# A change to a kernel

A Trainium2 kernel in raw Bass. Each change is traced through the code before it is run; then its result is given, and at the end why.

## The inputs

From the reference program:

~~~python
kernel_name = 'mk_gnn_preln_d4_gnn_r32_33dd9b'
~~~

The reference program's inputs, by name, type and shape:

~~~text
x: float32 [3125, 64]
src: int32 [103125]
dst: int32 [103125]
edge_attr_16: float32 [103125, 16]
edge_attr_32: float32 [103125, 32]
L0_gnn_W_l: float32 [64, 64]
L0_gnn_b_l: float32 [64]
L0_gnn_W_r: float32 [64, 64]
L0_gnn_W_e: float32 [16, 64]
L0_gnn_b_e: float32 [64]
L1_gnn_W: float32 [64, 64]
L1_gnn_b: float32 [64]
L2_gnn_weights: float32 [3, 64, 64]
L3_gnn_W_f: float32 [160, 64]
L3_gnn_b_f: float32 [64]
L3_gnn_W_s: float32 [160, 64]
L3_gnn_b_s: float32 [64]
L3_gnn_gamma: float32 [64]
L3_gnn_beta: float32 [64]
~~~

## The kernel

This version passes the check below. Parts that the changes do not touch are left out, as marked.

~~~python
import concourse.bass as bass
from concourse import mybir
from concourse.bass import ds
from contextlib import ExitStack
N_NODES = 3125
FEAT = 64
N_EDGES = 103125
P = 128
TILES = -(-N_NODES // P)
NPAD = TILES * P
LAST = N_NODES - (TILES - 1) * P
CHUNKS = -(-N_EDGES // (8 * P)) * 8
PAIRS = CHUNKS // 2
PAIRS_PER_ROW = 4
PAIR_ROWS = PAIRS // PAIRS_PER_ROW
QUADS = CHUNKS // 4
EDGE_F = 32
EDGE_D = 16
LAYERS = 5
# ... lines 20 to 25 stand in the diff
    f32, bf16, i32, i16 = mybir.dt.float32, mybir.dt.bfloat16, mybir.dt.int32, mybir.dt.int16
    ALU, ACT, AX = mybir.AluOpType, mybir.ActivationFunctionType, mybir.AxisListType
    table_p = nc.dram_tensor("table_p", [NPAD, 2 * FEAT], f32, kind="Internal").ap()
    table_q = nc.dram_tensor("table_q", [NPAD, 2 * FEAT], f32, kind="Internal").ap()
    with ExitStack() as ctx:
        def sb(name, shape, dt):
            return ctx.enter_context(nc.sbuf_tensor(name, shape, dt))
        def sem(name):
            return ctx.enter_context(nc.semaphore(name))
        adj = sb("adj", [P, TILES * NPAD], bf16)
        arena = sb("arena", [P, ARENA], bf16)
        A3 = adj[:, :].rearrange("p (k d) -> p k d", k=TILES)
        def views(base, wanted, limit):
            found, at = {}, 0
            for name, words, dt in wanted:
                v = base[:, at:at + 2 * words]
                found[name] = v if dt == bf16 else v.bitcast(dt)
# ... lines 43 to 57 stand in the diff
        xs, hs, ts = (L[k].rearrange("p (t f) -> p t f", f=FEAT) for k in ("x", "h", "t"))
        y12 = L["y12"].rearrange("p (t f) -> p t f", f=2 * FEAT)
        y3 = L["y3"].rearrange("p (t f) -> p t f", f=66)
        t12 = L["t12"].rearrange("p (s n) -> p s n", s=2)
        t3 = L["t3"].rearrange("p (s n) -> p s n", s=2)
        SLOTS = 8
        M = views(adj, [("node_iota", NPAD // 2, i16), ("srcf", CHUNKS, f32), ("src_i", CHUNKS, i32),
                        ("dst_i", CHUNKS, i32), ("oh", SLOTS * NPAD // 2, bf16), ("e_t", 2 * 512, f32),
                        ("gp", 2 * 512, f32), ("gq", 2 * 512, f32), ("z", 2 * 512, f32),
                        ("en", 2 * 256, f32), ("ab", 2 * 256, f32), ("ln", 2 * 256, f32),
                        ("hm", 2 * 256, f32), ("m1", 256, bf16), ("m2", 256, bf16), ("m3", 256, bf16),
                        ("msg", TILES * FEAT, f32), ("pq", 2 * 256, f32), ("zeros", 256, bf16),
# ... lines 70 to 82 stand in the diff
        wlast = sb("wlast", [ECAT, FEAT], f32)
        wpq = sb("wpq", [FEAT, 4 * FEAT], f32)
        bpq = sb("bpq", [1, 4 * FEAT], f32)
# ... lines 86 to 114 stand in the diff
        s_cat = sem("s_cat"); s_catT = sem("s_catT"); s_catS = sem("s_catS"); s_catO = sem("s_catO")
        s_catU = sem("s_catU")
        s_pq = [sem(f"s_pq{b}") for b in range(2)]; s_io3 = sem("s_io3"); s_idx3 = sem("s_idx3"); s_in3 = sem("s_in3")
        s_et = [sem(f"s_et{b}") for b in range(2)]; s_g = [sem(f"s_g{b}") for b in range(2)]
        s_z = sem("s_z"); s_add1 = sem("s_add1"); s_add = sem("s_add"); s_en = sem("s_en"); s_ab = sem("s_ab")
        s_e2 = sem("s_e2"); s_ln = sem("s_ln"); s_one = sem("s_one"); s_rcp = sem("s_rcp"); s_mx = sem("s_mx")
        s_hm = sem("s_hm"); s_m1 = sem("s_m1"); s_r1 = sem("s_r1"); s_m2 = sem("s_m2"); s_m3 = sem("s_m3")
        s_oh3 = sem("s_oh3"); s_sc = sem("s_sc"); s_now = sem("s_now"); s_go = sem("s_go"); s_z3 = sem("s_z3");
# ... lines 123 to 132 stand in the diff
                                   skip_runtime_bounds_check_because="a tile's pairs end at its last pair")
            return ds(c, 1)
        n_weights = 0
        @block.sync
        def _(sp):
            nonlocal n_weights
            sp.dma_start(S["dst_i"], dst_cols).then_inc(s_in, 16)
# ... lines 140 to 151 stand in the diff
            for l, w in enumerate(w_list):
                moves += [(w12[0:64, l, 0:64], w), (w12[64:128, l, 0:64], w), (w3[0:64, l, 0:64], w)]
            moves += [(wroot[:, :], sage_wr), (wlast[0:16, :], sage_we), (wlast[16:17, :], sage_be),
                      (wlast[17:18, :], sage_bl)]
# ... lines 156 to 158 left out
                          (bpq[:, 128 + 64 * k:128 + 64 * (k + 1)], b_row),
                          (wedge[:, 64 * k:64 * (k + 1)], w[128:160, :])]
            for k, v in enumerate((gcn_b, gamma, beta)):
                moves.append((vecs[:, k, :], v.rearrange("o f -> (o f)").partition_broadcast(P)))
# ... lines 163 to 170 stand in the diff
                b = t % 2
                v = M["pq"][:, 256 * b:256 * (b + 1)]
                sp.dma_start(table_p[P * t:P * (t + 1), :], v[:, 0:128]).then_inc(s_pq[b], 16)
                sp.dma_start(table_q[P * t:P * (t + 1), :], v[:, 128:256]).then_inc(s_pq[b], 16)
            sp.dma_start(M["src_i"], src_cols).then_inc(s_in3, 16)
            sp.dma_start(M["dst_i"], dst_cols).then_inc(s_in3, 16)
            with sp.Fori(0, QUADS // 2) as i:
                for b in range(2):
                    sp.wait_ge(s_z, 2 * i + b + 1)
                    sp.dma_start(M["e_t"][0:EDGE_F, 512 * b:512 * (b + 1)],
                                 e32t[:, ds(i * 1024 + 512 * b, 512)]).then_inc(s_et[b], 16)
            sp.wait_ge(s_fin, 1)
            full = (TILES - 1) * P
            sp.dma_start(out[0:full, :].rearrange("(t p) f -> p t f", p=P), xs[:, 0:TILES - 1, :]).then_inc(s_out, 16)
            sp.dma_start(out[full:N_NODES, :], xs[0:LAST, TILES - 1, :]).then_inc(s_out, 16)
            sp.wait_ge(s_out, 32)
# ... lines 187 to 207 stand in the diff
            pool.wait_ge(s_idx3, 1)
            for b in range(2):
                pool.wait_ge(s_pq[b], 32 * ((TILES + 1 - b) // 2))
            with pool.Fori(0, QUADS // 2) as i:
                for b in range(2):
                    pool.wait_ge(s_add, 2 * i + b + 1)
                    now = M["now"][:, 8 * b:8 * b + 8]
                    g.tensor_copy(now[:, 0:4], M["src_i"][:, ds(i * 8 + 4 * b, 4)])
                    g.tensor_copy(now[:, 4:8], M["dst_i"][:, ds(i * 8 + 4 * b, 4)]).then_inc(s_now, 1)
                    pool.wait_ge(s_now, 2 * i + b + 1)
                    pool.sem_inc(s_go, 1)
                    for c in range(4):
                        o = 512 * b + 128 * c
                        g.indirect_dma_start(out=M["gp"][:, o:o + 128], out_offset=None, in_=table_p,
                                             in_offset=bass.IndirectOffsetOnAxis(ap=now[:, c:c + 1], axis=0)
                                             ).then_inc(s_g[b], 16)
                        g.indirect_dma_start(out=M["gq"][:, o:o + 128], out_offset=None, in_=table_q,
                                             in_offset=bass.IndirectOffsetOnAxis(ap=now[:, 4 + c:5 + c], axis=0)
                                             ).then_inc(s_g[b], 16)
        @block.vector
        def _(v):
            dve = nc.vector
            chain = [0]
            def link(ins):
                chain[0] += 1
                ins.then_inc(s_ch, 1)
                v.wait_ge(s_ch, chain[0])
            dve.memset(w12[:], 0.0)
            dve.memset(bpq[:], 0.0)
# ... lines 237 to 332 stand in the diff
            wide = [P, TILES, FEAT]
            def over(s):
                return s.unsqueeze(2).broadcast_to(wide)
            n_std = [0]
            def layernorm_relu():
                link(dve.tensor_reduce(stat[:, 0, :], xs, AX.X, ALU.add))
                link(dve.tensor_scalar(stat[:, 0, :], stat[:, 0, :], -1.0 / FEAT, None, ALU.mult))
                link(dve.tensor_tensor(hs, xs, over(stat[:, 0, :]), ALU.add))
                link(dve.tensor_tensor(ts, hs, hs, ALU.mult))
                link(dve.tensor_reduce(stat[:, 1, :], ts, AX.X, ALU.add))
                dve.tensor_scalar(stat[:, 1, :], stat[:, 1, :], 1.0 / FEAT, 1e-5, ALU.mult, ALU.add).then_inc(s_var, 1)
                n_std[0] += 1
                v.wait_ge(s_std, n_std[0])
                link(dve.reciprocal(stat[:, 2, :], stat[:, 2, :]))
                link(dve.tensor_tensor(hs, hs, over(stat[:, 2, :]), ALU.mult))
                link(dve.tensor_scalar(hs, hs, 0.0, None, ALU.max))
            def split_y(y, l):
                link(dve.tensor_copy(y12[:, :, 0:FEAT], y))
                link(dve.tensor_tensor(ts, y, y12[:, :, 0:FEAT], ALU.subtract))
                link(dve.tensor_copy(y12[:, :, FEAT:2 * FEAT], ts))
                dve.tensor_tensor(y3[:, :, 0:FEAT], ts, y12[:, :, FEAT:2 * FEAT], ALU.subtract).then_inc(s_y, 1)
            link(dve.memset(y3[:, :, FEAT:FEAT + 2], 1.0))
            ps3 = [bank(2), bank(3)]
            po = [bank(4), bank(5)]
            for l in range(LAYERS):
# ... lines 358 to 361 left out
                elif l == 1:
                    link(dve.tensor_tensor(ts, hs, over(scale[:, 1, :]), ALU.mult))
# ... lines 364 to 368 left out
                for g in range(GROUPS):
# ... lines 370 to 377 left out
                    tt = slice(4 * g, 4 * g + n)
# ... lines 379 to 383 left out
                    dve.tensor_tensor(ts[:, tt, :], o[:, 0:n, 0:FEAT], sc.unsqueeze(2).broadcast_to([P, n, FEAT]),
                                      ALU.mult).then_inc(s_used, 1)
                v.wait_ge(s_used, GROUPS * (l + 1) + 2)
                if l == 0:
                    v.wait_ge(s_e16, 16 * TILES)
                    dve.tensor_tensor(ecat[:, :, 0:EDGE_D], ecat[:, :, 0:EDGE_D],
                                      ecat[:, :, EDGE_D:EDGE_D + 1].broadcast_to([P, TILES, EDGE_D]),
                                      ALU.mult).then_inc(s_cat, 1)
                    d24 = adj[:, 0:(TILES - 1) * (NPAD + P)].rearrange("p (k d) -> p k d", k=TILES - 1)[:, :, 0:P]
                    link(dve.tensor_tensor(d24, d24, ident16[:, :].unsqueeze(1).broadcast_to([P, TILES - 1, P]), ALU.add))
                    dl = A3[:, TILES - 1, NPAD - P:NPAD]
                    link(dve.tensor_tensor(dl, dl, ident16[:, :], ALU.add))
                    link(dve.tensor_scalar(scale[:, 2, :], cnt[:, :], 1.0, None, ALU.add))
                    link(dve.reciprocal(scale[:, 2, :], scale[:, 2, :]))
                    dve.tensor_copy(stat[:, 1, :], scale[:, 2, :]).then_inc(s_var, 1)
# ... lines 399 to 402 left out
                    for g in range(GROUPS):
                        n = min(4, TILES - 4 * g)
                        v.wait_ge(s_catO, g + 1)
                        dve.tensor_tensor(xs[:, 4 * g:4 * g + n, :], xs[:, 4 * g:4 * g + n, :],
                                          bank(0, FEAT * n).rearrange("p (t f) -> p t f", f=FEAT),
                                          ALU.add).then_inc(s_catU, 1)
                    v.wait_ge(s_catU, GROUPS)
                elif l == 1:
                    link(dve.tensor_tensor(xs, xs, ts, ALU.add))
                    link(dve.tensor_tensor(xs, xs, vecs[:, 0:1, :].broadcast_to(wide), ALU.add))
                elif l == 4:
                    link(dve.tensor_tensor(xs, xs, ts, ALU.add))
            layernorm_relu()
            v.sem_inc(s_cat, 1)
            for t in range(TILES):
# ... lines 418 to 421 left out
                dve.tensor_copy(M["pq"][:, 256 * b:256 * (b + 1)], bank(b, 256)).then_inc(s_catU, 1)
            v.wait_ge(s_in3, 32)
            v.wait_ge(s_io3, 1)
            link(dve.tensor_copy(M["srcf"], M["src_i"]))
            link(dve.memset(M["zeros"], 0.0))
            link(dve.tensor_scalar(M["dst_i"], M["dst_i"], float(N_NODES - 1), None, ALU.min))
            dve.tensor_scalar(M["src_i"], M["src_i"], float(N_NODES - 1), None, ALU.min).then_inc(s_idx3, 1)
            v.sem_inc(s_add, 2)
            v.wait_ge(s_idx3, 1)
            with v.Fori(0, QUADS // 2) as i:
                for b in range(2):
                    q = i * 2 + b
                    def half(name, lo=0, n=256):
                        return M[name][:, n * b + lo:n * b + lo + n]
                    def one_hot(c):
                        slot = 4 * b + c
                        v.wait_ge(s_sc, i * 8 + (4 * b + c + 1))
                        dve.tensor_scalar(M["oh"][:, slot * NPAD:(slot + 1) * NPAD], M["node_iota"],
                                          M["srcf"][:, ds(i * 8 + 4 * b + c, 1)], None,
                                          ALU.is_equal).then_inc(s_oh3, 1)
# ... lines 442 to 444 left out
                    dve.tensor_tensor(zb, M["gp"][:, 512 * b:512 * (b + 1)], bank(4 + b), ALU.add).then_inc(s_add1, 1)
                    v.wait_ge(s_add1, q + 1)
                    dve.tensor_tensor(zb, zb, M["gq"][:, 512 * b:512 * (b + 1)], ALU.add).then_inc(s_add, 1)
# ... lines 448 to 452 left out
                    dve.tensor_scalar(en, en, 1.0, None, ALU.add).then_inc(s_one, 1)
                    v.wait_ge(s_ln, q + 1)
                    dve.scalar_tensor_tensor(ln, z3[:, :, FEAT:P], 0.0, ln, ALU.max, ALU.add).then_inc(s_mx, 1)
# ... lines 456 to 459 left out
                    dve.tensor_tensor(hm, en, ln, ALU.mult).then_inc(s_hm, 1)
# ... lines 461 to 464 left out
                    v.wait_ge(s_m1, q + 1)
                    dve.tensor_tensor(half("hm"), half("hm"), m1, ALU.subtract).then_inc(s_r1, 1)
                    one_hot(3)
                    v.wait_ge(s_m2, q + 1)
                    dve.tensor_tensor(m3, half("hm"), m2, ALU.subtract).then_inc(s_m3, 1)
            link(dve.tensor_tensor(xs, xs, hs, ALU.add))
            v.wait_ge(s_tile, TILES + 1)
            msg = M["msg"].rearrange("p (t f) -> p t f", f=FEAT)
            dve.tensor_copy(M["msg"], ps[:, 0:TILES * FEAT]).then_inc(s_msg, 1)
            v.wait_ge(s_sum, 1)
            link(dve.tensor_scalar(bn[:, 0, :], bank(6, FEAT), -1.0 / N_NODES, None, ALU.mult))
            link(dve.tensor_tensor(msg, msg, bn[:, 0:1, :].broadcast_to(wide), ALU.add))
            dve.tensor_tensor(ts, msg, msg, ALU.mult).then_inc(s_sq, 1)
            v.wait_ge(s_sqs, 1)
            dve.tensor_scalar(bn[:, 1, :], bank(7, FEAT), 1.0 / N_NODES, 1e-5, ALU.mult, ALU.add).then_inc(s_bnv, 1)
            v.wait_ge(s_bns, 1)
            link(dve.reciprocal(bn[:, 2, :], bn[:, 2, :]))
            link(dve.tensor_tensor(bn[:, 2, :], bn[:, 2, :], vecs[:, 1, :], ALU.mult))
            link(dve.tensor_tensor(msg, msg, bn[:, 2:3, :].broadcast_to(wide), ALU.mult))
            link(dve.tensor_tensor(msg, msg, vecs[:, 2:3, :].broadcast_to(wide), ALU.add))
            dve.tensor_tensor(xs, xs, msg, ALU.add).then_inc(s_fin, 1)
        @block.scalar
# ... lines 487 to 498 stand in the diff
                act.wait_ge(s_var, n_var[0])
                a.activation(stat[:, 2, :], stat[:, 1, :], ACT.Sqrt).then_inc(s_std, 1)
            def cat_group(at, with_last):
# ... lines 502 to 504 left out
                if with_last:
                    a.copy(t3[0:ECAT, b, 0:P * n], bank(7)[0:ECAT, 0:P * n])
                a.copy(t12[0:FEAT, b, 0:P * n], bank(6)[0:FEAT, 0:P * n]).then_inc(s_catS, 1)
            for l in range(LAYERS):
                if l < 3:
                    root()
                for g in range(GROUPS):
# ... lines 512 to 516 left out
                    a.copy(t12[:, b, 0:P * n], bank(b, P * n)).then_inc(s_t12, 1)
# ... lines 518 to 525 left out
            with act.Fori(0, QUADS // 2) as i:
                for b in range(2):
# ... lines 528 to 540 left out
                    a.copy(M["m1"][:, 256 * b:256 * (b + 1)], M["hm"][:, 256 * b:256 * (b + 1)]).then_inc(s_m1, 1)
                    act.wait_ge(s_r1, q + 1)
                    a.copy(M["m2"][:, 256 * b:256 * (b + 1)], M["hm"][:, 256 * b:256 * (b + 1)]).then_inc(s_m2, 1)
            act.wait_ge(s_bnv, 1)
            a.activation(bn[:, 2, :], bn[:, 1, :], ACT.Sqrt).then_inc(s_bns, 1)
        @block.tensor
        def _(pe):
# ... lines 548 to 586 stand in the diff
                if G >= 2:
                    pe.wait_ge(s_t12, G - 1)
                    pe.wait_ge(s_t3, G - 1)
                for k in range(TILES):
                    mm(bank(b, n), y12[:, k, :], A3[:, k, 512 * g:512 * g + n], start=(k == 0), stop=(k == TILES - 1))
                for k in range(TILES):
                    last = mm(bank(2 + b)[0:65, 0:n], y3[:, k, 0:65], A3[:, k, 512 * g:512 * g + n],
                              start=(k == 0), stop=(k == TILES - 1))
                last.then_inc(s_agg, 1)
            def project(l, g):
# ... lines 597 to 601 left out
                for i in range(min(4, TILES - 4 * g)):
                    o = ps[:, 512 * (4 + b) + P * i:512 * (4 + b) + P * i + 65]
                    mm(o, t12[:, b, P * i:P * (i + 1)], w12[:, l, :], start=True, stop=False)
                    last = mm(o, t3[0:65, b, P * i:P * (i + 1)], w3[:, l, :], start=False, stop=True)
                last.then_inc(s_proj, 1)
            def cat_group(at, with_last):
                g = at % GROUPS
                n = min(4, TILES - 4 * g)
                for i in range(n):
                    last = nc.tensor.transpose(bank(6)[0:FEAT, P * i:P * (i + 1)], hs[:, 4 * g + i, :], ident[:, :])
                    if with_last:
                        last = nc.tensor.transpose(bank(7)[0:ECAT, P * i:P * (i + 1)], ecat[:, 4 * g + i, :], ident[:, :])
                last.then_inc(s_catT, 1)
                pe.wait_ge(s_catS, at + 1)
            pe.wait_ge(s_w, 16 * n_weights)
            pe.sem_inc(s_used, 2)
            for l in range(LAYERS):
# ... lines 619 to 626 left out
                if l == 0:
                    pe.wait_ge(s_cat, 1)
                    for g in range(GROUPS):
# ... lines 630 to 633 left out
                        for i in range(n):
                            o = bank(0)[:, FEAT * i:FEAT * (i + 1)]
                            mm(o, t12[0:FEAT, b, P * i:P * (i + 1)], wroot[:, :], start=True, stop=False)
                            last = mm(o, t3[0:ECAT, b, P * i:P * (i + 1)], wlast[:, :], start=False, stop=True)
                        last.then_inc(s_catO, 1)
            pe.wait_ge(s_cat, 2)
            for g in range(GROUPS):
                b, n = g % 2, min(4, TILES - 4 * g)
                cat_group(GROUPS + g, False)
                for i in range(n):
# ... lines 644 to 646 left out
                    o = bank(t % 2, 4 * FEAT)
                    mm(o, t12[0:FEAT, b, P * i:P * (i + 1)], wpq[:, :], start=True, stop=False)
                    mm(o, ones[0:1, :], bpq[:, :], start=False, stop=True).then_inc(s_catO, 1)
# ... lines 650 to 653 left out
            pe.sem_inc(s_z, 2)
            pe.sem_inc(s_sc, SLOTS)
            def attributes(q, b, trips):
                pe.wait_ge(s_et[b], trips * 16 + 16)
                pe.wait_ge(s_add, q + 1)
                for c in range(4):
                    last = mm(ps[:, 512 * (4 + b) + P * c:512 * (4 + b) + P * (c + 1)],
                              M["e_t"][0:EDGE_F, 512 * b + P * c:512 * b + P * (c + 1)], wedge[:, :],
                              start=True, stop=True)
                last.then_inc(s_z, 1)
            def scatter(q, b):
                pe.wait_ge(s_m3, q + 1)
                for c in range(4):
                    pe.wait_ge(s_oh3, q * 4 + (c + 1))
                    row0 = (4 * b + c) * NPAD
                    for k in range(TILES):
                        for part in ("m1", "m2", "m3"):
                            last = mm(ps[:, FEAT * k:FEAT * (k + 1)], M["oh"][:, row0 + P * k:row0 + P * (k + 1)],
                                      M[part][:, 256 * b + FEAT * c:256 * b + FEAT * (c + 1)], start=False, stop=False)
                    last.then_inc(s_sc, 1)
# ... lines 674 to 682 left out
            for k in range(4):
                last = mm(ps[:, 512 * k:512 * k + 1], M["zeros"][:, 0:P], M["zeros"][:, 0:1], start=False, stop=True)
            last.then_inc(s_tile, 1)
            msg = M["msg"].rearrange("p (t f) -> p t f", f=FEAT)
            pe.wait_ge(s_msg, 1)
            for t in range(TILES):
                last = mm(bank(6, FEAT), ones[:, :], msg[:, t, :], start=(t == 0), stop=(t == TILES - 1))
            last.then_inc(s_sum, 1)
            pe.wait_ge(s_sq, 1)
            for t in range(TILES):
                rows = P if t < TILES - 1 else LAST
                last = mm(bank(7, FEAT), ones[0:rows, :], ts[0:rows, t, :], start=(t == 0), stop=(t == TILES - 1))
            last.then_inc(s_sqs, 1)
def kernel(x, src, dst, edge_attr_16, edge_attr_32, L0_gnn_W_l, L0_gnn_b_l, L0_gnn_W_r, L0_gnn_W_e, L0_gnn_b_e,
# ... lines 697 to 707 left out
    dst_rows = padded(dst, CHUNKS * P, PAD).reshape(CHUNKS, P)
    row = lambda a: np.asarray(a).reshape(1, FEAT)
# ... lines 710 to 728 left out
~~~

## The check

Each version is built for the chip and then run in the instruction-level simulator with its race detector on. The run must end, and the outputs must be finite and agree with the reference within bounds. A version can fail by a data race, a semaphore race, a deadlock, NaN or inf, wrong values, a read of memory that it has not written, or a refusal by the build. The simulator fills memory that was never written with NaN and refuses most reads of bytes that still belong to an earlier tile.

## Change 1, to the kernel above

~~~diff
--- before.py
+++ after.py
@@ -20,6 +20,9 @@
 GROUPS = -(-TILES // 4)
 ECAT = EDGE_D + 2
 PAD = 4095
+WIN = 32
+WINDOWS = NPAD // WIN
+MOV = TILES * WIN
 ARENA = 18600
 def gnn_program(nc, x, src_cols, dst_cols, dst_rows, e16, e32t, sage_wl, sage_bl, sage_wr, sage_we,
                 sage_be, gcn_w, gcn_b, mean_wt, wf, bf_, ws, bs_, gamma, beta, out):
@@ -43,15 +46,22 @@
                 at += 2 * words
             assert at <= limit, at
             return found
-        B = views(arena, [("node_iota", NPAD // 2, i16), ("srcf", CHUNKS, f32), ("dstf", CHUNKS, f32),
-                          ("oh_src", NPAD, bf16), ("oh_dst", P, bf16), ("later", CHUNKS, f32),
-                          ("flag_ids", CHUNKS * 3 // 2, bf16), ("zeros", 256, bf16)], ARENA)
-        oh_src = B["oh_src"].rearrange("p (s n) -> p s n", s=2)
-        oh_dst = B["oh_dst"].rearrange("p (s n) -> p s n", s=2)
-        flag_ids = B["flag_ids"].rearrange("p (c k) -> p c k", k=3)
-        S = views(adj, [("src_i", CHUNKS, i32), ("dst_i", CHUNKS, i32), ("drow", 2 * 512, i32),
-                        ("ids_i", CHUNKS * 3, i32), ("ids", CHUNKS * 3 // 2, bf16), ("junk", P, bf16),
-                        ("pair_dst", PAIRS_PER_ROW * 256, i32)], TILES * NPAD)
+        B = views(arena, [("iota", MOV // 2, i16), ("key_lo", CHUNKS, f32), ("key_mv", CHUNKS, f32),
+                          ("oh_lo", P, bf16), ("oh_mv", MOV, bf16), ("tmp_i", P, i32), ("bounds", 8, f32),
+                          ("row", 5 * WINDOWS, f32), ("wgrid", 3 * WINDOWS, f32)], ARENA)
+        tmp_i, bounds = B["tmp_i"], B["bounds"]
+        row = B["row"][0:1, :].rearrange("p (k w) -> p k w", k=5)
+        wgrid = B["wgrid"].rearrange("p (k w) -> p k w", k=3)
+        oh_lo = B["oh_lo"].rearrange("p (s n) -> p s n", s=2)
+        oh_mv = B["oh_mv"].rearrange("p (s n) -> p s n", s=2)
+        S = views(adj, [("src_i", CHUNKS, i32), ("dst_i", CHUNKS, i32), ("ka", CHUNKS, i32), ("kb", CHUNKS, i32),
+                        ("pair_dst", PAIRS_PER_ROW * 256, i32), ("dlo", CHUNKS, f32), ("dhi", CHUNKS, i32),
+                        ("oh_dhi", CHUNKS * TILES // 2, bf16), ("oh_dlo", 8 * P // 2, bf16),
+                        ("seen", PAIRS * TILES // 2, bf16), ("seen_at", PAIRS * TILES, f32),
+                        ("rows", TILES * 256, i32), ("pair_no", PAIRS, i32), ("edge_no", 256, i32),
+                        ("node_no", TILES, i32), ("tile_no", TILES, i32), ("win_i", 3 * WINDOWS, i32),
+                        ("hit", PAIRS_PER_ROW * 2 * WINDOWS, f32)], TILES * NPAD)
+        hit = S["hit"].rearrange("p (q a w) -> p q a w", q=PAIRS_PER_ROW, a=2)
         L = views(arena, [("x", TILES * FEAT, f32), ("h", TILES * FEAT, f32), ("t", TILES * FEAT, f32),
                           ("y12", TILES * FEAT, bf16), ("y3", TILES * 33, bf16),
                           ("t12", 1024, f32), ("t3", 1024, f32)], ARENA)
@@ -70,13 +80,14 @@
                         ("now", 16, i32)], TILES * NPAD)
         ident = sb("ident", [P, P], f32)
         ident16 = sb("ident16", [P, P], bf16)
-        after = sb("after", [P, P], f32)
+        zeros = sb("zeros", [P, P], bf16)
         ones = sb("ones", [P, P], f32)
-        last_id = sb("last_id", [P, TILES], f32)
+        last_pair = sb("last_pair", [P, TILES], f32)
         cnt = sb("cnt", [P, TILES], f32)
         scale = sb("scale", [P, 3, TILES], f32)
         stat = sb("stat", [P, 3, TILES], f32)
         gat_i = sb("gat_i", [P, TILES], i32)
+        gat_e = sb("gat_e", [P, TILES], i32)
         w12 = sb("w12", [P, LAYERS, 65], f32)
         w3 = sb("w3", [65, LAYERS, 65], f32)
         wroot = sb("wroot", [FEAT, FEAT], f32)
@@ -86,29 +97,23 @@
         ecat = sb("ecat", [P, TILES, ECAT], f32)
         wedge = sb("wedge", [EDGE_F, 2 * FEAT], f32)
         vecs = sb("vecs", [P, 3, FEAT], f32)
-        bounds = sb("bounds", [P, 2 * PAIRS_PER_ROW], f32)
-        tgrid = sb("tgrid", [P, 2, TILES], f32)
         pnum = sb("pnum", [P, 2, PAIRS_PER_ROW], f32)
-        hit = sb("hit", [P, PAIRS_PER_ROW, 2, TILES], f32)
-        ext = sb("ext", [2 * TILES, 1], f32)
-        row = sb("row", [1, 5, TILES], f32)
-        trip = sb("trip", [1, 3, TILES], i32)
-        tmp_i = sb("tmp_i", [P, P], i32)
+        ext = sb("ext", [WINDOWS, 2], f32)
+        trip = sb("trip", [1, 3, WINDOWS], i32)
+        pnum_i = sb("pnum_i", [P, 8], i32)
         bn = sb("bn", [P, 3, FEAT], f32)
-        eps = sb("eps", [P, 1], f32)
         ps = ctx.enter_context(nc.psum_tensor("ps", [P, 8 * 512], f32))
         def bank(b, n=512):
             return ps[:, 512 * b:512 * b + n]
-        adj_acc = ps[:, 0:NPAD]
-        last_acc = ps[:, 7 * 512:7 * 512 + 1]
-        s_const = sem("s_const"); s_const_v = sem("s_const_v"); s_w = sem("s_w"); s_in = sem("s_in")
+        adj_acc = [ps[:, 0:MOV], ps[:, 1024:1024 + MOV]]
+        s_const = sem("s_const"); s_w = sem("s_w"); s_in = sem("s_in")
         s_wz = sem("s_wz")
         s_ch = sem("s_ch")
-        s_drow = [sem(f"s_drow{b}") for b in range(2)]; s_drow_free = sem("s_drow_free")
         s_pair = sem("s_pair"); s_hit = sem("s_hit"); s_hitT = sem("s_hitT"); s_ext = sem("s_ext")
         s_extT = sem("s_extT"); s_trip = sem("s_trip"); s_ready = sem("s_ready")
-        s_oh = sem("s_oh"); s_chunk = sem("s_chunk"); s_tile = sem("s_tile"); s_merge = sem("s_merge"); s_lastz = sem("s_lastz")
-        s_adj_v = sem("s_adj_v"); s_adj_a = sem("s_adj_a")
+        s_oh = sem("s_oh"); s_chunk = sem("s_chunk"); s_tile = sem("s_tile");
+        s_adj = sem("s_adj"); s_win = sem("s_win"); s_lp = sem("s_lp"); s_rows = sem("s_rows")
+        s_seen_c = sem("s_seen_c"); s_seen_o = sem("s_seen_o"); s_seen_a = sem("s_seen_a")
         s_x = sem("s_x"); s_gat = sem("s_gat"); s_e16 = sem("s_e16")
         s_var = sem("s_var"); s_std = sem("s_std"); s_y = sem("s_y"); s_agg = sem("s_agg")
         s_t12 = sem("s_t12"); s_t3 = sem("s_t3"); s_proj = sem("s_proj"); s_used = sem("s_used")
@@ -123,10 +128,10 @@
         s_msg = sem("s_msg"); s_sum = sem("s_sum"); s_sq = sem("s_sq"); s_sqs = sem("s_sqs")
         s_bnv = sem("s_bnv"); s_bns = sem("s_bns"); s_fin = sem("s_fin"); s_out = sem("s_out")
         block = ctx.enter_context(nc.Block())
-        def tile_trip(eng, t):
-            first = eng.value_load(trip[0:1, 0, ds(t, 1)], min_val=0, max_val=PAIRS - 1)
-            count = eng.value_load(trip[0:1, 1, ds(t, 1)], min_val=1, max_val=PAIRS)
-            before = eng.value_load(trip[0:1, 2, ds(t, 1)], min_val=0, max_val=PAIRS * TILES)
+        def window_trip(eng, t):
+            first = eng.value_load(trip[0:1, 0, ds(t, 1)], min_val=0, max_val=PAIRS - 2)
+            count = eng.value_load(trip[0:1, 1, ds(t, 1)], min_val=2, max_val=PAIRS)
+            before = eng.value_load(trip[0:1, 2, ds(t, 1)], min_val=0, max_val=PAIRS * WINDOWS)
             return first, count, before
         def chunk_of(first, j, a):
             c = nc.s_assert_within((first + j) * 2 + a, 0, CHUNKS - 1,
@@ -140,12 +145,6 @@
             sp.dma_start(S["src_i"], src_cols).then_inc(s_in, 16)
             sp.dma_start(S["pair_dst"][0:PAIR_ROWS, :],
                          dst_rows.rearrange("(r q) e -> r (q e)", r=PAIR_ROWS)).then_inc(s_pair, 16)
-            dflat = dst_rows.rearrange("c e -> (c e)")
-            with sp.Fori(0, QUADS // 2) as i:
-                for b in range(2):
-                    sp.wait_ge(s_drow_free, 2 * i + b + 1)
-                    sp.dma_start(S["drow"][:, 512 * b:512 * (b + 1)],
-                                 dflat[ds(i * 1024 + 512 * b, 512)].partition_broadcast(P)).then_inc(s_drow[b], 16)
             sp.wait_ge(s_wz, 1)
             w_list = [sage_wl, gcn_w] + [mean_wt[64 * l:64 * (l + 1), :] for l in range(3)]
             moves = []
@@ -163,8 +162,7 @@
             for to, of in moves:
                 sp.dma_start(to, of).then_inc(s_w, 16)
             n_weights = len(moves)
-            sp.wait_ge(s_adj_v, TILES + 1)
-            sp.wait_ge(s_adj_a, TILES + 1)
+            sp.wait_ge(s_adj, WINDOWS + 2)
             sp.dma_start(xs, x.rearrange("(t p) f -> p t f", p=P)).then_inc(s_x, 16)
             for t in range(TILES):
                 sp.wait_ge(s_catU, GROUPS + t + 1)
@@ -187,21 +185,27 @@
         @block.gpsimd
         def _(pool):
             g = nc.gpsimd
-            g.iota(B["node_iota"], pattern=[[1, NPAD]], base=0, channel_multiplier=0)
-            idv = S["ids_i"].rearrange("p (c k) -> p c k", k=3)
-            g.iota(idv[:, :, 0], pattern=[[512, QUADS], [0, 4]], base=0, channel_multiplier=0)
-            g.iota(idv[:, :, 1], pattern=[[0, QUADS], [128, 4]], base=0, channel_multiplier=0)
-            g.iota(idv[:, :, 2], pattern=[[0, CHUNKS]], base=1, channel_multiplier=1)
-            g.iota(tmp_i[:], pattern=[[1, P]], base=0, channel_multiplier=-1).then_inc(s_const, 1)
-            pool.wait_ge(s_const_v, 1)
-            g.iota(tmp_i[:, 0:25], pattern=[[P, TILES]], base=0, channel_multiplier=0)
-            g.iota(tmp_i[:, 25:50], pattern=[[P, TILES]], base=P, channel_multiplier=0)
-            g.iota(tmp_i[:, 50:54], pattern=[[1, 4]], base=1, channel_multiplier=4)
-            g.iota(tmp_i[:, 54:58], pattern=[[-1, 4]], base=PAIRS, channel_multiplier=-4).then_inc(s_const, 1)
+            g.iota(tmp_i[:], pattern=[[1, P]], base=0, channel_multiplier=-1)
+            g.iota(B["iota"], pattern=[[1, MOV]], base=0, channel_multiplier=0)
+            g.iota(S["win_i"][:, 0:WINDOWS], pattern=[[WIN, WINDOWS]], base=0, channel_multiplier=0)
+            g.iota(S["win_i"][:, WINDOWS:2 * WINDOWS], pattern=[[WIN, WINDOWS]], base=WIN, channel_multiplier=0)
+            g.iota(S["win_i"][:, 2 * WINDOWS:3 * WINDOWS], pattern=[[P, WINDOWS]], base=0, channel_multiplier=0)
+            g.iota(pnum_i[:, 0:4], pattern=[[1, 4]], base=1, channel_multiplier=4)
+            g.iota(pnum_i[:, 4:8], pattern=[[-1, 4]], base=PAIRS, channel_multiplier=-4)
+            g.iota(S["tile_no"], pattern=[[1, TILES]], base=0, channel_multiplier=0)
+            g.iota(S["node_no"], pattern=[[P, TILES]], base=0, channel_multiplier=1)
+            g.iota(S["edge_no"], pattern=[[1, 256]], base=1, channel_multiplier=0)
+            g.iota(S["pair_no"], pattern=[[1, PAIRS]], base=1, channel_multiplier=0).then_inc(s_const, 1)
+            pool.wait_ge(s_lp, 1)
+            pair_rows = dst_rows.rearrange("(r a) e -> r (a e)", a=2)
+            for t in range(TILES):
+                g.indirect_dma_start(out=S["rows"][:, 256 * t:256 * (t + 1)], out_offset=None, in_=pair_rows,
+                                     in_offset=bass.IndirectOffsetOnAxis(ap=gat_i[:, t:t + 1], axis=0)
+                                     ).then_inc(s_rows, 16)
             pool.wait_ge(s_gat, 1)
             for t in range(TILES):
                 g.indirect_dma_start(out=ecat[:, t, 0:EDGE_D], out_offset=None, in_=e16,
-                                     in_offset=bass.IndirectOffsetOnAxis(ap=gat_i[:, t:t + 1], axis=0)
+                                     in_offset=bass.IndirectOffsetOnAxis(ap=gat_e[:, t:t + 1], axis=0)
                                      ).then_inc(s_e16, 16)
             pool.wait_ge(s_used, LAYERS * GROUPS + 2)
             g.iota(M["node_iota"], pattern=[[1, NPAD]], base=0, channel_multiplier=0).then_inc(s_io3, 1)
@@ -237,96 +241,102 @@
             link(dve.memset(w3[:], 0.0))
             dve.memset(w3[64:65, :, 64:65], 1.0).then_inc(s_wz, 1)
             dve.memset(ones[:], 1.0)
-            dve.memset(eps[:], 1e-5)
-            dve.memset(last_id[:], 0.0)
-            dve.memset(B["zeros"], 0.0)
+            dve.memset(zeros[:], 0.0)
             v.wait_ge(s_const, 1)
             dve.tensor_scalar(ident[:], tmp_i[:], 0.0, None, ALU.is_equal)
             dve.tensor_scalar(ident16[:], tmp_i[:], 0.0, None, ALU.is_equal)
-            dve.tensor_copy(S["ids"], S["ids_i"])
-            dve.tensor_scalar(after[:], tmp_i[:], 0.0, None, ALU.is_gt).then_inc(s_const_v, 1)
+            dve.tensor_copy(wgrid[:, :, :], S["win_i"].rearrange("p (a w) -> p a w", a=3))
+            link(dve.tensor_copy(pnum[:, :, :], pnum_i[:, :].rearrange("p (a t) -> p a t", a=2)))
+            v.wait_ge(s_pair, 16)
+            r = slice(0, PAIR_ROWS)
+            pd = S["pair_dst"][r, :].rearrange("p (q e) -> p q e", q=PAIRS_PER_ROW)
+            dve.tensor_reduce(bounds[r, 0:4], pd, AX.X, ALU.min)
+            link(dve.tensor_reduce(bounds[r, 4:8], pd, AX.X, ALU.max))
+            for q in range(PAIRS_PER_ROW):
+                dve.tensor_scalar(hit[r, q, 0, :], wgrid[r, 0, :], bounds[r, 4 + q:5 + q], None, ALU.is_le).then_inc(s_ch, 1)
+            chain[0] += PAIRS_PER_ROW
+            v.wait_ge(s_ch, chain[0])
+            for q in range(PAIRS_PER_ROW):
+                dve.scalar_tensor_tensor(hit[r, q, 0, :], wgrid[r, 1, :], bounds[r, q:q + 1], hit[r, q, 0, :],
+                                         ALU.is_gt, ALU.mult).then_inc(s_ch, 1)
+            chain[0] += PAIRS_PER_ROW
+            v.wait_ge(s_ch, chain[0])
+            for q in range(PAIRS_PER_ROW):
+                dve.tensor_scalar(hit[r, q, 1, :], hit[r, q, 0, :], pnum[r, 0, q:q + 1], None, ALU.mult).then_inc(s_ch, 1)
+            chain[0] += PAIRS_PER_ROW
+            v.wait_ge(s_ch, chain[0])
+            for q in range(PAIRS_PER_ROW):
+                last = dve.tensor_scalar(hit[r, q, 0, :], hit[r, q, 0, :], pnum[r, 1, q:q + 1], None, ALU.mult)
+            last.then_inc(s_hit, 1)
             v.wait_ge(s_in, 32)
-            dve.tensor_copy(B["srcf"], S["src_i"])
-            link(dve.tensor_copy(B["dstf"], S["dst_i"]))
-            v.wait_ge(s_const, 2)
-            dve.tensor_copy(tgrid[:, :, :], tmp_i[:, 0:50].rearrange("p (a t) -> p a t", a=2))
-            dve.tensor_copy(pnum[:, :, :], tmp_i[:, 50:58].rearrange("p (a t) -> p a t", a=2))
-            v.wait_ge(s_pair, 16)
-            pd = S["pair_dst"][0:PAIR_ROWS, :].rearrange("p (q e) -> p q e", q=PAIRS_PER_ROW)
-            dve.tensor_reduce(bounds[0:PAIR_ROWS, 0:4], pd, AX.X, ALU.min)
-            link(dve.tensor_reduce(bounds[0:PAIR_ROWS, 4:8], pd, AX.X, ALU.max))
-            r = slice(0, PAIR_ROWS)
-            for q in range(PAIRS_PER_ROW):
-                link(dve.tensor_scalar(hit[r, q, 0, :], tgrid[r, 0, :], bounds[r, 4 + q:5 + q], None, ALU.is_le))
-                link(dve.scalar_tensor_tensor(hit[r, q, 0, :], tgrid[r, 1, :], bounds[r, q:q + 1], hit[r, q, 0, :],
-                                              ALU.is_gt, ALU.mult))
-                dve.tensor_scalar(hit[r, q, 1, :], hit[r, q, 0, :], pnum[r, 0, q:q + 1], None, ALU.mult).then_inc(s_ch, 1)
-                chain[0] += 1
-                v.wait_ge(s_ch, chain[0])
-                link(dve.tensor_scalar(hit[r, q, 0, :], hit[r, q, 0, :], pnum[r, 1, q:q + 1], None, ALU.mult))
-            dve.memset(row[:, 4, :], 0.0).then_inc(s_hit, 1)
+            src_i, dst_i, ka, kb = S["src_i"], S["dst_i"], S["ka"], S["kb"]
+            dve.tensor_scalar(ka, dst_i, 5, 7, ALU.logical_shift_right, ALU.logical_shift_left)
+            link(dve.tensor_scalar(kb, src_i, P - 1, None, ALU.bitwise_and))
+            link(dve.tensor_tensor(B["key_lo"], ka, kb, ALU.add))
+            dve.tensor_scalar(ka, src_i, 7, 5, ALU.logical_shift_right, ALU.logical_shift_left)
+            link(dve.tensor_scalar(kb, dst_i, WIN - 1, None, ALU.bitwise_and))
+            link(dve.tensor_tensor(B["key_mv"], ka, kb, ALU.add))
+            dve.tensor_scalar(S["dhi"], dst_i, 7, None, ALU.logical_shift_right)
+            link(dve.tensor_scalar(kb, dst_i, P - 1, None, ALU.bitwise_and))
+            link(dve.tensor_copy(S["dlo"], kb))
+            oh_dhi = S["oh_dhi"].rearrange("p (c t) -> p c t", t=TILES)
+            big = [P, CHUNKS, TILES]
+            link(dve.tensor_tensor(oh_dhi, S["tile_no"].unsqueeze(1).broadcast_to(big),
+                                   S["dhi"].unsqueeze(2).broadcast_to(big), ALU.is_equal))
             v.wait_ge(s_hitT, 1)
-            dve.tensor_reduce(ext[:, :], ps[0:2 * TILES, 0:PAIR_ROWS * 4], AX.X, ALU.max).then_inc(s_ext, 1)
+            dve.tensor_reduce(ext[:, 0:1], ps[0:WINDOWS, 0:PAIRS], AX.X, ALU.max)
+            dve.tensor_reduce(ext[:, 1:2], ps[0:WINDOWS, 512:512 + PAIRS], AX.X, ALU.max).then_inc(s_ext, 1)
             v.wait_ge(s_extT, 1)
-            er = ps[0:1, 512:512 + 2 * TILES]
-            link(dve.tensor_scalar(row[:, 0, :], er[:, 0:TILES], -1.0, float(PAIRS), ALU.mult, ALU.add))
-            link(dve.tensor_scalar(row[:, 0, :], row[:, 0, :], float(PAIRS - 1), None, ALU.min))
-            link(dve.tensor_tensor(row[:, 1, :], er[:, TILES:2 * TILES], row[:, 0, :], ALU.subtract))
-            link(dve.tensor_scalar(row[:, 1, :], row[:, 1, :], 1.0, None, ALU.max))
+            er = ps[0:1, 1024:1024 + 2 * WINDOWS]
+            link(dve.memset(row[:, 4, :], 0.0))
+            link(dve.tensor_scalar(row[:, 0, :], er[:, 0:WINDOWS], -1.0, float(PAIRS), ALU.mult, ALU.add))
+            link(dve.tensor_scalar(row[:, 0, :], row[:, 0, :], float(PAIRS - 2), None, ALU.min))
+            link(dve.tensor_tensor(row[:, 1, :], er[:, WINDOWS:2 * WINDOWS], row[:, 0, :], ALU.subtract))
+            link(dve.tensor_scalar(row[:, 1, :], row[:, 1, :], 2.0, None, ALU.max))
             link(dve.tensor_tensor_scan(row[:, 2, :], row[:, 1, :], row[:, 4, :], 0.0, ALU.add, ALU.add))
             link(dve.tensor_tensor(row[:, 3, :], row[:, 2, :], row[:, 1, :], ALU.subtract))
             dve.tensor_copy(trip[:, 0:2, :], row[:, 0:2, :])
             link(dve.tensor_copy(trip[:, 2, :], row[:, 3, :]))
-            v.sem_inc(s_drow_free, 2)
-            with v.Fori(0, QUADS // 2) as i:
-                for b in range(2):
-                    v.wait_ge(s_drow[b], i * 16 + 16)
-                    for c in range(4):
-                        col = ds(i * 8 + (4 * b + c), 1)
-                        ins = dve.scalar_tensor_tensor(
-                            S["junk"][:, 128 * (c % 2):128 * (c % 2) + 128],
-                            S["drow"][:, 512 * b + 128 * c:512 * b + 128 * c + 128], B["dstf"][:, col], after[:],
-                            ALU.is_equal, ALU.mult, accum_out=B["later"][:, col])
-                        ins.then_inc(s_merge, 1)
-                        v.wait_ge(s_merge, i * 8 + (4 * b + c + 1))
-                    v.sem_inc(s_drow_free, 1)
-            m0 = CHUNKS
-            link(dve.tensor_scalar(B["later"], B["later"], 0.0, None, ALU.is_equal))
-            link(dve.tensor_tensor(flag_ids, S["ids"].rearrange("p (c k) -> p c k", k=3),
-                                   B["later"].unsqueeze(2).broadcast_to([P, CHUNKS, 3]), ALU.mult))
-            dve.memset(last_acc, 0.0).then_inc(s_lastz, 1)
-            v.wait_ge(s_lastz, 1)
-            v.sem_inc(s_adj_v, 1)
+            v.sem_inc(s_seen_c, 8)
+            with v.Fori(0, PAIRS // 4) as i:
+                for c in range(8):
+                    v.wait_ge(s_seen_c, i * 8 + (c + 1))
+                    dve.tensor_scalar(S["oh_dlo"][:, P * c:P * (c + 1)], B["iota"][:, 0:P],
+                                      S["dlo"][:, ds(i * 8 + c, 1)], None, ALU.is_equal).then_inc(s_seen_o, 1)
+            v.wait_ge(s_seen_a, PAIRS // 2 + 2)
+            big = [P, PAIRS, TILES]
+            link(dve.scalar_tensor_tensor(
+                S["seen_at"].rearrange("p (r t) -> p r t", t=TILES), S["seen"].rearrange("p (r t) -> p r t", t=TILES),
+                0.0, S["pair_no"].unsqueeze(2).broadcast_to(big), ALU.is_gt, ALU.mult))
+            link(dve.tensor_reduce(last_pair[:], S["seen_at"].rearrange("p (r t) -> p t r", t=TILES), AX.X, ALU.max))
+            dve.tensor_scalar(gat_i[:], last_pair[:], -1.0, 0.0, ALU.add, ALU.max).then_inc(s_lp, 1)
+            v.wait_ge(s_rows, 16 * TILES)
+            rows = S["rows"].rearrange("p (t e) -> p t e", t=TILES)
+            big = [P, TILES, 256]
+            link(dve.tensor_tensor(rows, rows, S["node_no"].unsqueeze(2).broadcast_to(big), ALU.is_equal))
+            link(dve.tensor_tensor(rows, rows, S["edge_no"].unsqueeze(1).broadcast_to(big), ALU.mult))
+            link(dve.tensor_reduce(stat[:, 0, :], rows, AX.X, ALU.max))
+            link(dve.tensor_scalar(stat[:, 1, :], last_pair[:], 256.0, -257.0, ALU.mult, ALU.add))
+            link(dve.tensor_tensor(stat[:, 1, :], stat[:, 1, :], stat[:, 0, :], ALU.add))
+            link(dve.tensor_scalar(stat[:, 1, :], stat[:, 1, :], 0.0, None, ALU.max))
+            dve.tensor_copy(gat_e[:], stat[:, 1, :]).then_inc(s_gat, 1)
+            v.wait_ge(s_gat, 1)
             v.sem_inc(s_ready, 1)
-            def merge(t, wait_for):
-                v.wait_ge(s_merge, wait_for)
-                dve.tensor_tensor(last_id[:, ds(t, 1)], last_id[:, ds(t, 1)], last_acc,
-                                  ALU.max).then_inc(s_merge, 1)
-            with v.Fori(0, TILES) as t:
-                first, count, before = tile_trip(v, t)
+            def window_chunks(w, first, before, j):
+                for a in range(2):
+                    v.wait_ge(s_chunk, (before + j) * 2 + (a + 1))
+                    col = chunk_of(first, j, a)
+                    dve.tensor_scalar(oh_lo[:, a, :], B["iota"][:, 0:P], wgrid[:, 2, ds(w, 1)], B["key_lo"][:, col],
+                                      ALU.add, ALU.is_equal)
+                    dve.tensor_scalar(oh_mv[:, a, :], B["iota"], B["key_mv"][:, col], None,
+                                      ALU.is_equal).then_inc(s_oh, 1)
+            with v.Fori(0, WINDOWS) as w:
+                first, count, before = window_trip(v, w)
                 with v.Fori(0, count) as j:
-                    for a in range(2):
-                        v.wait_ge(s_chunk, (before + j) * 2 + (a + 1))
-                        merge(t, (before + j) * 2 + t * 2 + (m0 + a))
-                        col = chunk_of(first, j, a)
-                        dve.tensor_scalar(oh_src[:, a, :], B["node_iota"], B["srcf"][:, col], None, ALU.is_equal)
-                        dve.tensor_scalar(oh_dst[:, a, :], B["node_iota"][:, ds(t * P, P)], B["dstf"][:, col],
-                                          None, ALU.is_equal).then_inc(s_oh, 1)
-                for a in range(2):
-                    v.wait_ge(s_chunk, (before + count) * 2 + (a + 1))
-                    merge(t, (before + count) * 2 + t * 2 + (m0 + a))
-                v.wait_ge(s_merge, (before + count) * 2 + t * 2 + (m0 + 2))
-                dve.memset(last_acc, 0.0).then_inc(s_lastz, 1)
-                v.wait_ge(s_lastz, t + 2)
-                v.wait_ge(s_tile, t + 1)
-                dve.tensor_copy(A3[:, 16:TILES, ds(t * P, P)],
-                                ps[:, 2048:NPAD].rearrange("p (k d) -> p k d", d=P)).then_inc(s_adj_v, 1)
-            v.wait_ge(s_adj_v, TILES + 1)
-            v.wait_ge(s_adj_a, TILES + 1)
+                    window_chunks(w, first, before, j)
+            v.wait_ge(s_adj, WINDOWS + 2)
             v.wait_ge(s_w, 16 * n_weights)
-            link(dve.tensor_scalar(stat[:, 0, :], last_id[:], -1.0, 0.0, ALU.add, ALU.max))
-            dve.tensor_copy(gat_i[:], stat[:, 0, :]).then_inc(s_gat, 1)
-            link(dve.tensor_scalar(stat[:, 1, :], last_id[:], 0.0, None, ALU.is_gt))
+            link(dve.tensor_scalar(stat[:, 1, :], last_pair[:], 0.0, None, ALU.is_gt))
             dve.memset(ecat[:, :, EDGE_D + 1:ECAT], 1.0)
             link(dve.tensor_copy(ecat[:, :, EDGE_D], stat[:, 1, :]))
             v.wait_ge(s_x, 16)
@@ -487,12 +497,19 @@
         def _(act):
             a = nc.scalar
             a.preload_act_table(ACT.Sqrt)
+            act.sem_inc(s_seen_a, 2)
+            with act.Fori(0, PAIRS // 4) as i:
+                for b in range(2):
+                    act.wait_ge(s_seen_c, i * 8 + (4 * b + 12))
+                    a.copy(S["seen"][:, ds(i * (4 * TILES) + 2 * TILES * b, 2 * TILES)],
+                           bank(4 + b, 2 * TILES)).then_inc(s_seen_a, 1)
             act.wait_ge(s_ready, 1)
-            act.sem_inc(s_adj_a, 1)
-            with act.Fori(0, TILES) as t:
-                act.wait_ge(s_tile, t + 1)
-                a.copy(A3[:, 0:16, ds(t * P, P)],
-                       ps[:, 0:2048].rearrange("p (k d) -> p k d", d=P)).then_inc(s_adj_a, 1)
+            act.sem_inc(s_adj, 2)
+            with act.Fori(0, WINDOWS // 2) as i:
+                for b in range(2):
+                    act.wait_ge(s_win, i * 2 + (b + 1))
+                    a.copy(A3[:, :, ds(i * (2 * WIN) + WIN * b, WIN)],
+                           adj_acc[b].rearrange("p (k d) -> p k d", d=WIN)).then_inc(s_adj, 1)
             n_var = [0]
             def root():
                 n_var[0] += 1
@@ -548,39 +565,45 @@
             mm = nc.tensor.matmul
             pe.wait_ge(s_hit, 1)
             r = slice(0, PAIR_ROWS)
-            for q in range(PAIRS_PER_ROW):
-                last = mm(ps[0:2 * TILES, q * PAIR_ROWS:(q + 1) * PAIR_ROWS],
-                          hit[r, q, :, :].rearrange("p a t -> p (a t)"), ident[r, 0:PAIR_ROWS], start=True, stop=True)
+            for a in range(2):
+                for q in range(PAIRS_PER_ROW):
+                    last = mm(ps[0:WINDOWS, 512 * a + q * PAIR_ROWS:512 * a + (q + 1) * PAIR_ROWS],
+                              hit[r, q, a, :], ident[r, 0:PAIR_ROWS], start=True, stop=True)
             last.then_inc(s_hitT, 1)
             pe.wait_ge(s_ext, 1)
-            mm(ps[0:1, 512:512 + 2 * TILES], ext[:, :], ident[0:2 * TILES, 0:2 * TILES], start=True,
-               stop=True).then_inc(s_extT, 1)
+            for a in range(2):
+                last = mm(ps[0:1, 1024 + WINDOWS * a:1024 + WINDOWS * (a + 1)], ext[:, a:a + 1],
+                          ident[0:WINDOWS, 0:WINDOWS], start=True, stop=True)
+            last.then_inc(s_extT, 1)
+            oh_dhi = S["oh_dhi"].rearrange("p (c t) -> p c t", t=TILES)
+            with pe.Fori(0, PAIRS // 4) as i:
+                for b in range(2):
+                    pe.wait_ge(s_seen_a, i * 2 + (b + 1))
+                    for c in range(4 * b, 4 * b + 4):
+                        pe.wait_ge(s_seen_o, i * 8 + (c + 1))
+                        o = bank(4 + b)[:, TILES * (c % 4 // 2):TILES * (c % 4 // 2 + 1)]
+                        mm(o, S["oh_dlo"][:, P * c:P * (c + 1)], oh_dhi[:, ds(i * 8 + c, 1), :],
+                           start=(c % 2 == 0), stop=(c % 2 == 1)).then_inc(s_seen_c, 1)
             pe.wait_ge(s_ready, 1)
-            pe.wait_ge(s_const_v, 1)
             pe.sem_inc(s_chunk, 2)
-            zl = B["zeros"][:, 0:P]
-            zr = B["zeros"][:, 0:512]
-            with pe.Fori(0, TILES) as t:
-                first, count, before = tile_trip(pe, t)
-                pe.wait_ge(s_adj_a, t + 1)
-                pe.wait_ge(s_adj_v, t + 1)
-                for k in range(7):
-                    n = min(512, NPAD - 512 * k)
-                    mm(bank(k, n), zl, zr[:, 0:n], start=True, stop=False)
-                with pe.Fori(0, count) as j:
-                    for a in range(2):
-                        pe.wait_ge(s_oh, (before + j) * 2 + (a + 1))
-                        for k in range(TILES):
-                            mm(adj_acc[:, P * k:P * (k + 1)], oh_src[:, a, P * k:P * (k + 1)], oh_dst[:, a, :],
-                               start=False, stop=False)
-                        pe.wait_ge(s_merge, (before + j) * 2 + t * 2 + (CHUNKS + a + 2))
-                        for k in range(3):
-                            last = mm(last_acc, oh_dst[:, a, :],
-                                      flag_ids[:, chunk_of(first, j, a), k], start=(k == 0), stop=(k == 2))
-                        last.then_inc(s_chunk, 1)
-                for k in range(7):
-                    last = mm(ps[:, 512 * k:512 * k + 1], zl, zr[:, 0:1], start=False, stop=True)
-                last.then_inc(s_tile, 1)
+            def window_chunks(b, first, before, j, start):
+                for a in range(2):
+                    pe.wait_ge(s_oh, (before + j) * 2 + (a + 1))
+                    for lo, n in ((0, 512), (512, MOV - 512)):
+                        last = mm(adj_acc[b][:, lo:lo + n], oh_lo[:, a, :], oh_mv[:, a, lo:lo + n],
+                                  start=start and a == 0, stop=False)
+                    last.then_inc(s_chunk, 1)
+            with pe.Fori(0, WINDOWS // 2) as i:
+                for b in range(2):
+                    w = i * 2 + b
+                    first, count, before = window_trip(pe, w)
+                    pe.wait_ge(s_adj, w + 1)
+                    window_chunks(b, first, before, 0, True)
+                    with pe.Fori(1, count) as j:
+                        window_chunks(b, first, before, j, False)
+                    for lo in (0, 512):
+                        last = mm(adj_acc[b][:, lo:lo + 1], zeros[:, :], zeros[:, 0:1], start=False, stop=True)
+                    last.then_inc(s_win, 1)
             def aggregate(l, g):
                 b, n = g % 2, min(4, TILES - 4 * g) * P
                 G = GROUPS * l + g
~~~

### Trace

1. The diff, in its order.
   - Constants: adds WIN=32, WINDOWS=100, MOV=800.
   - Views: rebuilds B (arena) and S (adj), with windows, keys, `seen`, `rows` and `hit`.
   - Tensors and semaphores: `after`, `last_id`, `eps` and others go; `zeros`, `last_pair`, `gat_e`, `pnum_i` come. `adj_acc` becomes banks 0-1 and 2-3. `s_adj_v`, `s_adj_a`, `s_merge`, `s_drow` go; `s_adj`, `s_win`, `s_lp`, `s_rows`, `s_seen_*` come; `s_tile` stays declared.
   - `window_trip` replaces `tile_trip`.
   - SP: drops the drow loop and waits `s_adj` before loading x.
   - Pool: new iotas, a row gather, and e16 gathered through `gat_e`.
   - DVE: new hits, keys, seen phase, last-edge search and window loop.
   - ACT: seen copies (banks 4, 5) and window copies.
   - PE: hit transposes in banks 0-1, ext in bank 2, seen matmuls, window matmuls ending in `s_win`.

2. Space. CHUNKS=808, PAIRS=404, PAIR_ROWS=101. B in bf16 units: 800+1616+1616+256+1600+256+16+1000+600 = 7760, under 18600. S: 6464+2048+1616+1616+20200+1024+10100+20200+12800+808+512+50+50+600+1600 = 79688, under 80000 by 312 units. The separate tensors shrink: about 2964 bytes leave and 1596 arrive per partition. Both asserts hold.

3. Constants and hits. Are the eleven iotas complete at `s_const` 1? Only the last increments, but each Q7 core takes its instructions in turn and completion needs all eight cores, so the last covers the earlier ones. `hit[r,q,0,:]` is written under four `s_ch` increments, with `chain[0] += PAIRS_PER_ROW` and a wait before each dependent round. The conditions are 32w <= max and 32w+32 > min. `hit` plane 0 becomes 404-pair and plane 1 pair+1. The PE output is [100,101] at 512a+101q, ending at column 404 of bank a. The ext rows land at 1024..1223 and `er` reads exactly those.

4. Can a trip run past pair 403? `first` is clipped to 402 and `count` raised to 2. A window with no hit gives first=402, count=2. A window whose sole pair is 403 gives first=402, count=404-402=2. Pair 402 alone gives 403-402=1, raised to 2. The sum never exceeds 404, and extra pairs cannot match a foreign window's key. `before` stays at most 40400, exact in fp32.

5. Keys. `key_lo` = ((dst>>5)<<7)+(src&127), matched against iota+128w. `key_mv` = ((src>>7)<<5)+(dst&31), matched against 0..799. Destination pads of 4095 give window 127, never met. The shifts and AND take int32 to int32, and the adds come as separate instructions after `link`. ka is rewritten only after key_lo's link. The accumulator's k*32+d layout matches `A3[:, :, ds(...,32)]`.

6. Seen phase. DVE adds 8 to `s_seen_c` before any PE increment can occur, because PE first needs `s_seen_o` 1. DVE at (i,c) waits 8i+c+1, which is PE's release of slot c in trip i-1. ACT waits 12 for i=0,b=0, that is 8 plus four matmuls; at i=50,b=1 it waits 416 = 8+408. PE waits `s_seen_a` 2i+b+1, satisfied by the earlier copy of that bank. After trip 100 `s_seen_a` is 2+202=204, which is PAIRS//2+2. The second group's start=True in a bank clears bits only after the first group is finished. `seen` indices 100i+50b reach 10100 exactly.

7. Last edge. `last_pair` holds pair+1; `gat_i` goes to Pool under `s_lp`; 25 gathers bring `s_rows` to 400, the value waited for. stat = 256*lp-257+pos gives the zero-based edge number. Pool's e16 gathers wait `s_gat`, incremented by the copy into `gat_e`. `s_ready` follows, so every S reader is done before ACT writes A3 over S.

8. Window phase. PE adds 2 to `s_chunk`; DVE for chunk n waits n+1, the release of chunk n-2. Each `oh_mv` write increments `s_oh`, with `oh_lo` ahead of it on the strict FIFO; PE waits n+1. PE waits `s_adj` >= w+1: at w=0 ACT's initial 2 passes it; at w=50 it needs 51 = 2+49 copies, including w=48 of the same banks; at w=99 it needs 100. ACT's last copy gives 102, which is WINDOWS+2 in both SP and DVE. `start and a == 0` starts both banks once per window, as the Trainium skill's PSUM page asks of a group's first matmul. The inner `Fori(1, count)` runs at least once. No bank clash appears.

9. Removed blocks and their waits. The old PE tile loop ended `last.then_inc(s_tile, 1)` once in each of 25 trips. The new window loop ends `last.then_inc(s_win, 1)` instead. Does anything still count those 25? ACT's and DVE's adjacency waits on `s_tile` went with their loops. Outside the diff, after the edge loop, DVE still executes `v.wait_ge(s_tile, TILES + 1)`, that is >= 26. The printed increment left is the single one after PE's four closing matmuls on `M["zeros"]`. Before the change the sum was 25+1=26, exactly the wait; now it is 1.

10. Could another increment fill the gap? The printed lines have none. Lines 674 to 682 are left out, but they belong to the passing version, whose printed increments already make 26. DVE stays at the wait with `s_tile` at 1, so `dve.tensor_copy(M["msg"], ...)` never issues and `s_msg` stays 0. PE waits at `pe.wait_ge(s_msg, 1)`, ACT at `s_bnv`, SP at `s_fin`. No engine can advance, whatever the inputs or schedule.

11. Weighing. The window and seen counters close, and so do space and layout. Smaller uncertainties are builder acceptance of a [P,1,25] moving operand against a [P,25] output and of integer shift immediates; no printed line refuses either. The stale count on `s_tile` is met on every schedule once the edge loop ends, so the forecast is a hang at the final batch normalisation.

Verdict before the run: it deadlocks (chance of passing: 3 in 100).

### Result

The version deadlocked.

~~~text
DeadlockException: Deadlock detected!
simulate(): machine quiescent with 51 timeline(s) still parked — deadlock:
  core 0 I-1358: parked on SemWait { wait: SyncWait { sync_type: semaphore, id: 114, ant_name: Some("s_tile"), wait_mode: sem_ge_imm, wait_value: Some(26), wait_reg: None }, receive_overhead_ns: 7 }
  core 0 I-1642: parked on SemWait { wait: SyncWait { sync_type: semaphore, id: 171, ant_name: Some("s_bnv"), wait_mode: sem_ge_imm, wait_value: Some(1), wait_reg: None }, receive_overhead_ns: 8 }
  core 0 I-191: parked on SemWait { wait: SyncWait { sync_type: semaphore, id: 173, ant_name: Some("s_fin"), wait_mode: sem_ge_imm, wait_value: Some(1), wait_reg: None }, receive_overhead_ns: 0 }
  core 0 I-5644: parked on SemWait { wait: SyncWait { sync_type: semaphore, id: 167, ant_name: Some("s_msg"), wait_mode: sem_ge_imm, wait_value: Some(1), wait_reg: None }, receive_overhead_ns: 29 }
[cut]
~~~

## Trying a fix

Step 9 found this fault. The message shows I-1358 parked on `s_tile` for 26, while the new code gives it one increment; `s_msg`, `s_bnv` and `s_fin`, each awaited at 1, hang behind it. The listing is cut. The wait has to ask for 1.

~~~diff
--- before.py
+++ after.py
@@ -479,5 +479,5 @@
                     dve.tensor_tensor(m3, half("hm"), m2, ALU.subtract).then_inc(s_m3, 1)
             link(dve.tensor_tensor(xs, xs, hs, ALU.add))
-            v.wait_ge(s_tile, TILES + 1)
+            v.wait_ge(s_tile, 1)
             msg = M["msg"].rearrange("p (t f) -> p t f", f=FEAT)
             dve.tensor_copy(M["msg"], ps[:, 0:TILES * FEAT]).then_inc(s_msg, 1)
~~~

The one increment left on `s_tile` follows PE's four closing matmuls, in banks 0 to 3 that `msg` is read from, so a wait for 1 still orders the copy after the last scatter. The other counts were closed in the trace, and the run reached this wait, so the earlier phases end. What remains open is the final values, which the deadlock hid, and bank 3's closing matmul. Chance of passing: 88 in 100.

The patched version passed the check.

The run confirms the repair: the final values, which the deadlock had hidden, also agree with the reference; the patched version was not run on a chip. The patch cures the fault. The wait still covers PE's four closing matmuls, so nothing of the change and no overlap is given up. The printed lines show no other wait on `s_tile` to mend.

## Why change 1 failed

The deciding rule is arithmetic from the code: the threshold of a `wait_ge` must not exceed the sum of the increments that remain, and must equal it where each of them adds 1 and the wait is to cover all of them. Before the change, the adjacency loop's increments made up the rest of that sum. A chip would hang too, since the debugging page of the Trainium skill lists unsatisfiable semaphore waits as a cause of hangs.

The trace in hindsight. The forecast was right, and steps 9 and 10 decided it. Step 10 mentions the left-out lines 674 to 682, but rests on the printed increments.

Step 2 has one false figure, "1596 arrive per partition". The arrivals are `zeros` 256, `last_pair` 100, `gat_e` 100, `ext` 8, `trip` 1200 and `pnum_i` 32, which make 1696 bytes. The separate tensors still shrink, and the view sums 7760 and 79688 recount correctly.

Step 11's doubts, the `[P,1,25]` moving operand and the integer shift immediates, are settled for the build and simulator. The patched version keeps both and passes.

To carry over. When a change removes or renames a semaphore increment, or alters how often it runs, find every wait on the old semaphore, including ones far outside the diff, and compare each threshold with the sum of increments that remain.
